# A change to a kernel

A Trainium2 kernel in raw Bass. Each change is traced through the code before it is run; then its result is given, and at the end why.

## The inputs

The reference program's inputs, by name, type and shape:

~~~text
x: float32 [2, 2048, 512]
ctx_1024: float32 [2, 128, 512]
L0_xattn_Wq: float32 [512, 512]
L0_xattn_bq: float32 [512]
L0_xattn_Wk: float32 [512, 512]
L0_xattn_bk: float32 [512]
L0_xattn_Wv: float32 [512, 512]
L0_xattn_bv: float32 [512]
L0_xattn_Wo: float32 [512, 512]
L0_xattn_bo: float32 [512]
L0_ffn_router_w: float32 [16, 512]
L0_ffn_correction_bias: float32 [16]
L0_ffn_gate_w: float32 [16, 512, 128]
L0_ffn_up_w: float32 [16, 512, 128]
L0_ffn_down_w: float32 [16, 128, 512]
L0_ffn_shared_gate_w: float32 [1024, 512]
L0_ffn_shared_up_w: float32 [1024, 512]
L0_ffn_shared_down_w: float32 [512, 1024]
~~~

## The kernel

This version passes the check below. Parts that the changes do not touch are left out, as marked.

~~~python
from contextlib import ExitStack
import numpy as np
import concourse.bass as bass
from concourse import mybir
F32 = mybir.dt.float32
F16 = mybir.dt.float16
ALU = mybir.AluOpType
ACT = mybir.ActivationFunctionType
AX_X = mybir.AxisListType.X
P = 128
B, L, D = 2, 2048, 512
M = 128
TOP_K = int(2 * np.log(L))
E, H = 16, 128
GROUPS, PER_GROUP, TOP_GROUPS, TOP_E = 4, 4, 2, 4
HS = 1024
SH = HS // H
KC = D // P
S = B * L
T = S // P
# ... lines 21 to 28 left out
NP = S * TOP_E
BLOCKS = (NP + E * (P - 1)) // P
COLUMNS = BLOCKS + BLOCKS % 2
UNROLLED = 8
LOOPED = BLOCKS // UNROLLED - 1
WITH = 2
FIRST = 5
SPLIT = E // (FIRST - WITH)
# ... lines 37 to 47 left out
LAST = range(FIRST * SH, S // BLK * SH)
# ... lines 49 to 88 left out
def build(nc, x, ctxT, wk, wqT, wv, wo, biases, bo, cb, routerT, gu_w, dn_w, const, const_r, out):
    with ExitStack() as ctx:
        def sem(name):
            return ctx.enter_context(nc.semaphore(name))
        KB = 1024
        R1, R2, R3 = 48 * KB, 96 * KB, 65280
        arena = ctx.enter_context(nc.sbuf_tensor("arena", [P, (R1 + R2 + R3) // 4], F32))
        def view(offset, shape, dt=F32):
            n = int(np.prod(shape))
            v = arena[:, offset // 4:(offset + n * (2 if dt == F16 else 4)) // 4]
            if dt != F32:
                v = v.bitcast(dt)
            if len(shape) == 2:
                v = v.rearrange("p (a b) -> p a b", a=shape[0])
            elif len(shape) == 3:
                v = v.rearrange("p (a b c) -> p a b c", a=shape[0], b=shape[1])
            return v
# ... lines 106 to 110 left out
        gu_hi_s, gu_lo_s = view(0, [SH, 2 * D], F16), view(16 * KB, [SH, 2 * D], F16)
        dn_hi_s, dn_lo_s = view(32 * KB, [SH, D], F16), view(40 * KB, [SH, D], F16)
# ... lines 113 to 117 left out
        xtb_c = view(o + 80 * KB, [2, 2 * KC, BLK], F16)
        gu_hi_r, gu_lo_r = view(o, [E, 2 * D], F16), view(o + 32 * KB, [E, 2 * D], F16)
        dn_hi_r, dn_lo_r = view(o + 64 * KB, [E, D], F16), view(o + 80 * KB, [E, D], F16)
        o1 = R1 + R2
        vo = view(o1 + 10368, [B, D])
        st = [view(o1 + 14464, [BLK]), view(o1 + 16512, [BLK])]
        s_silu, s_h = view(o1, [BLK]), view(o1 + 2 * KB, [BLK])
        s_hb = view(o1 + 4 * KB, [2, 2, BLK], F16)
        scores = view(o1 + 8 * KB, [T * E])
        xtb_p = arena[:, (o1 + 10368) // 4:(o1 + 10368 + 32 * KB) // 4].bitcast(F16).rearrange(
            "p (j r) -> p j r", j=2)[:, :, 0:2 * KC * BLK].rearrange("p j (n q) -> p j n q", n=2 * KC)
        o2 = o1 + 18560
        pt = [view(o2, [PTW]), view(o1, [PTW])]
        c_sb, c_t = view(o2 + 9216, [C_T]), view(o2 + 16 * KB, [NA * P])
        hi16 = [view(o2, [TB, D], F16), view(o2 + 32 * KB, [TB, D], F16)]
        lo16 = [view(o2 + 4 * KB, [TB, D], F16), view(o + 76 * KB, [TB, D], F16)]
        biased, tmp, cnt, slot = (view(o2 + 2 * KB * i, [T * E]) for i in range(4))
        xg = view(o2, [4, 2 * D], F16)
        counted = view(o1 + 8 * KB, [COLUMNS])
        router_rows = view(o2 + 8 * KB, [2 * KC, BLK], F16)
        x1b = view(o2 + 16 * KB, [TB, D])
        row_at = [o + 80 * KB, o2 + 16 * KB]
        row_c, row_k = ([view(v + KB * i, [NA * CW]) for v in row_at] for i in range(2))
        row_l = [view(v + 2 * KB, [NA * (CW + 1)]) for v in row_at]
        bo_sb = view(o2 + 12 * KB, [D])
        o3 = o2 + 24 * KB
        xn = view(o3, [TB, D])
        g_sb = view(o3 + 8 * KB, [KC, B * M])
        stage_gu = [view(8 * KB, [2 * D]), view(44 * KB, [2 * D]), view(o + 64 * KB, [2 * D]), view(o + 70 * KB, [2 * D])]
        stage_dn = [view(36 * KB, [D]), view(38 * KB, [D]), view(o + 68 * KB, [D]), view(o + 74 * KB, [D])]
        stage_r = [view(o3, [3 * D]), view(o3 + 6 * KB, [3 * D])]
        top8 = view(o + 89 * KB, [T, 8])
        top8_at = view(o + 90 * KB, [T, 8], mybir.dt.uint32)
        top8_e = view(o + 91 * KB, [T, 8])
        picked = [view(o + 92 * KB + KB * i, [T * E], F16) for i in range(TOP_E)]
        hot_row = [view(o2 + KB * i, [TOP_E, P], F16) for i in range(4)]
# ... lines 154 to 159 stand in the diff
        ybuf = [view(o + 8 * KB * r, [TOP_E, D]) for r in range(RING)]
        old = [view(o + 8 * KB * (RING + k), [TB, D]) for k in range(FIRST)]
        x1_end = {FIRST: x1b, **{k: view(o + 8 * KB * (RING + k - 1), [TB, D]) for k in range(FIRST + 1, NB)}}
        o4 = o3 + 12 * KB
        small = view(o4, [(R1 + R2 + R3 - o4) // 4])
        at = [0]
        def little(n, dt=F32):
            words = n if dt != F16 else (n + 1) // 2
            v = small[:, at[0]:at[0] + words]
            at[0] += words
            assert at[0] <= (R1 + R2 + R3 - o4) // 4
            return v if dt == F32 else v.bitcast(dt)
        I32 = mybir.dt.int32
        blocks_e = little(COLUMNS + 8, I32)
        chosen_after = little((T + 1) * E, F16)
        chosen = chosen_after[:, E:]
        bias_sb = little(3 * KC)
        bqk = little(B)
        id16 = little(P, F16)
        early = little(2 * TB * E)
        rt32 = little(KC * E)
        rt_hi, rt_lo = (little(KC * E, F16).rearrange("p (k e) -> p k e", k=KC) for _ in range(2))
        cb_sb = little(E)
        cr_sb = little(R_END)
        tri16, ones16 = little(P, F16), little(P, F16)
        stats = little(TB * 6).rearrange("p (t s) -> p t s", t=TB)
        by_block = view(o1 + 9216, [6 * NB, TB])
# ... lines 187 to 204 left out
        pair_row = little(NP // P, F16)
        places16 = little(COLUMNS, F16)
        token_id = little(T)
        token_now = little(8, I32)
        load_e, nblk, first_a, first_b, last_blk = (early[:, E * i:E * i + E] for i in range(5))
        bank = [ctx.enter_context(nc.psum_tensor(f"bank{i}", [P, 512], F32)) for i in range(8)]
        bank16 = [bk[:, :].bitcast(F16) for bk in bank]
        pt_dram = nc.dram_tensor("pt_dram", [B, P, PTW], F32)
        g_dram = nc.dram_tensor("g_dram", [B, M + L], F32)
        xr_dram = nc.dram_tensor("xr_dram", [S, 2 * D], F16)
        x1_dram = nc.dram_tensor("x1_dram", [S, D], F32)
        x1s_dram = nc.dram_tensor("x1s_dram", [FIRST, P, TB, D], F32)
        y_dram = nc.dram_tensor("y_dram", [BLOCKS * P, D], F32)
        x_rows = x.rearrange("(q t p) d -> q p t d", t=TB, p=P)
        xr_rows = xr_dram.rearrange("(q t p) d -> q p t d", t=TB, p=P)
# ... lines 220 to 223 left out
        def only(v, i, *rest):
            v = v[(slice(None), bass.ds(i, 1)) + rest]
# ... lines 226 to 229 left out
        def item(d, i):
            d = d[bass.ds(i, 1)]
# ... lines 232 to 234 left out
        def skewed(b, start, pitch, first, end):
            return bass.AP(pt_dram, b * P * PTW + start + first, [[pitch, P], [1, end - first]])
# ... lines 237 to 255 left out
        s_xbo = sem("x_plus_bo")
        s_st = [sem("circulant_in0"), sem("circulant_in1")]
        s_at, s_x1, s_bn = sem("attention_done"), sem("x1_ready"), sem("bn_stats_done")
        s_mv, s_rstd = sem("moments_ready"), sem("rstd_ready")
        s_xn0, s_hi0, s_lo0 = sem("block0_xn2_ready"), sem("block0_hi_ready"), sem("block0_lo_ready")
        s_var2, s_std2, s_xn2 = sem("var2_ready"), sem("std2_ready"), sem("xn2_ready")
        s_hi, s_lo = sem("xn2_hi_ready"), sem("xn2_lo_ready")
        s_tp2 = sem("xn2_turned")
        s_lg, s_lgs = sem("logits_done"), sem("logits_saved")
        s_x1w = sem("x1_written")
        s_xrw = [sem("xr_written0"), sem("xr_written1")]
        s_stage = [sem(f"stage_in{i}") for i in range(4)]
        s_stage_r = [sem("routed_stage_in0"), sem("routed_stage_in1")]
        s_whi, s_wlo = sem("shared_w_hi"), sem("shared_w_lo")
        s_wrd_r = sem("routed_w_read")
        s_whi_r, s_wlo_r = sem("routed_w_hi"), sem("routed_w_lo")
        s_rt = sem("router_split")
        s_sig, s_chosen, s_rank = sem("scores_ready"), sem("chosen_ready"), sem("ranks_done")
        s_expert, s_picked = sem("block_experts_ready"), sem("picked_used")
        s_hot, s_hot_used, s_tok = sem("one_hot_ready"), sem("one_hot_used"), sem("tokens_ready")
        s_token_now = sem("tokens_copied")
        s_ids = sem("token_ids_ready")
        s_dve = sem("dve_step")
        s_xt, s_x1i = sem("xt_in"), sem("x1_in")
# ... lines 280 to 286 stand in the diff
        s_rhh, s_rhl = sem("routed_h_hi"), sem("routed_h_lo")
        s_rd, s_ye = sem("routed_down"), sem("y_saved")
        s_yw = [sem(f"y_written{r}") for r in range(4)]
        s_yg = [sem(f"y_gathered{r}") for r in range(RING)]
        s_old = [sem(f"x1s_in{k}") for k in range(FIRST)]
        s_x1e = [sem(f"x1_in_late{k}") for k in range(NB - FIRST - 1)]
        s_cmb = sem("result_added")
        s_fin = sem("last_down_done")
        s_out = sem("out_written")
        turns = []
        for k, olds in enumerate(OLD):
            turns += [(FIRST + k, m) for m in range(sum(OLD[:k]), sum(OLD[:k + 1]))]
            turns += [(FIRST + k, (FIRST + k) * TB + t) for t in range(TB)]
        of_block = [[n for n, (k, m) in enumerate(turns) if k == FIRST + b] for b in range(len(OLD))]
        def result(m):
            return old[m // TB][:, m % TB, :] if m < FIRST * TB else x1_end[m // TB][:, m % TB, :]
        block = ctx.enter_context(nc.Block())
        PARTS = ((0, 0), (0, 1), (1, 0))
# ... lines 305 to 310 stand in the diff
            engine.wait_ge(s_const, 16)
        @block.sync
        def _(sp):
            sp.dma_start(ctx_sb, ctxT).then_inc(s_kw, 16)
            sp.dma_start(wk_sb[:, 0:KC // 2, :], wk[:, 0:KC // 2, :]).then_inc(s_kw, 16)
            sp.dma_start(bias_sb, biases).then_inc(s_kw, 16)
            sp.dma_start(wk_sb[:, KC // 2:KC, :], wk[:, KC // 2:KC, :]).then_inc(s_kw2, 16)
            for q in range(NB):
                sp.dma_start(x_sb[:, TB * q:TB * q + TB, :], x_rows[q]).then_inc(s_x[q], 16)
                if q == 0:
                    sp.dma_start(wq_sb, wqT).then_inc(s_qw, 16)
                    sp.dma_start(c_sb[:, 0:C_J0], const[:, 0:C_J0]).then_inc(s_const, 16)
                if q == 3:
                    sp.dma_start(wv_sb, wv).then_inc(s_vw, 16)
                    sp.dma_start(wo_sb, wo).then_inc(s_ow, 16)
                    sp.dma_start(c_sb[:, C_J0:C_T], const[:, C_J0:C_T]).then_inc(s_tables, 16)
                    sp.dma_start(c_t, const[:, C_T:C_END]).then_inc(s_tables, 16)
                    sp.dma_start(bo_sb, bo).then_inc(s_misc, 16)
                    sp.dma_start(rt32, routerT).then_inc(s_misc, 16)
                    sp.dma_start(cb_sb, cb).then_inc(s_misc, 16)
                    sp.dma_start(cr_sb, const_r).then_inc(s_misc, 16)
            def skew_early(b):
                sp.wait_ge(s_pt_sb, 4 * b + 3)
                sp.dma_start(pt_dram[b][:, M:M + EARLY], pt[b][:, M:M + EARLY]).then_inc(s_ptw[b], 16)
# ... lines 335 to 360 left out
            def circulant(k, j):
                sp.dma_start(st[j], bass.AP(g_dram, (k // (NB // B)) * (M + L) + k % (NB // B) * BLK + 1, [[1, P], [1, BLK]])
# ... lines 363 to 374 left out
            def turned(k, dst):
                sp.wait_ge(s_xrw[k % 2], 32 * (k // 2 + 1))
                return sp.dma_start_transpose(dst, xr_dram[k * BLK:(k + 1) * BLK, :])
            def for_router(k):
                sp.wait_ge(s_lg, k)
                turned(k, router_rows).then_inc(s_tp2, 16)
            def turned_in(k, dst):
                sp.wait_ge(s_xt, 16 * k)
                turned(k, dst).then_inc(s_xt, 16)
# ... lines 384 to 388 left out
            def routed_weights(n, j):
                if not isinstance(n, int) or n >= 2:
                    sp.wait_ge(s_wlo_r, n - 1)
                sp.dma_start(stage_r[j][:, 0:2 * D], item3(gu_w, SH + n)).then_inc(s_stage_r[j], 16)
                sp.dma_start(stage_r[j][:, 2 * D:3 * D], item3(dn_w, SH + n)).then_inc(s_stage_r[j], 16)
            def item3(d, i):
                return d[bass.ds(i, 1)].rearrange("a p n -> (a p) n")
# ... lines 396 to 437 left out
                    turned_in(WITH, xtb_p[:, 0, :, :])
            sp.wait_ge(s_lo, NB - 1)
            sp.wait_ge(s_xrw[1], 16 * NB)
            for n in range(2):
                routed_weights(n, n)
            x1s_out(1)
            sp.wait_ge(s_lg, NB)
            turned_in(WITH + 1, xtb_p[:, 1, :, :])
            sp.wait_ge(s_x1sw, 16 * 2)
            sp.wait_ge(s_x1w, 16 * NB)
            x1_in(2)
            def later_turned_in(k):
                turned_in(k, xtb_p[:, (k - WITH) % 2, :, :])
            def next_x1_in(k):
                sp.wait_ge(s_x1sw, 16 * (k + 1))
                x1_in(k + 1)
            for n in range(2, E):
                routed_weights(n, n % 2)
                if n in (9, 13):
                    k = 2 if n == 9 else 3
                    x1s_out(k)
                    next_x1_in(k)
                    later_turned_in(k + 2)
# ... lines 461 to 478 stand in the diff
                sp.wait_ge(s_yw[r], written(r))
            for k in range(FIRST):
                sp.dma_start(old[k], x1s_dram[k]).then_inc(s_old[k], 16)
            for k in range(FIRST + 1, NB):
                sp.dma_start(x1_end[k], x1_rows[k]).then_inc(s_x1e[k - FIRST - 1], 16)
            def result_out(m):
                sp.dma_start(out_tiles[m], result(m)).then_inc(s_out, 16)
            for b in range(NB - FIRST):
                for n in of_block[b][:OLD[b]]:
                    sp.wait_ge(s_cmb, TOP_E * (n + 1))
                    result_out(turns[n][1])
                for t in range(TB):
                    sp.wait_ge(s_x1s, TB * (FIRST + b) + t + 1)
                    result_out((FIRST + b) * TB + t)
                if b + 2 < NB - FIRST:
                    later_turned_in(FIRST + b + 2)
            sp.wait_ge(s_out, 16 * T)
        @block.tensor
        def _(pe):
            mm, turn = nc.tensor.matmul, nc.tensor.transpose
            def project(dst, lhs, rhs):
                for k in range(KC):
                    last = mm(dst, lhs(k), rhs(k), start=(k == 0), stop=(k == KC - 1))
                last.then_inc(s_mm, 1)
            def turn_first(q):
                for p, t in enumerate(ORDER):
# ... lines 505 to 511 left out
                    for k in range(KC):
                        last = turn(bank[t][:, k * P:k * P + P], xn[:, t, k * P:k * P + P], c_sb[:, C_ID:C_ID + P])
                    last.then_inc(s_tp, 1)
            def correlate(q):
# ... lines 516 to 519 left out
                for k in range(KC):
                    last = mm(bank[4 + q % 2][:, :], g_sb[:, k, b * M:b * M + M], xnT[q % 2][:, k, :],
# ... lines 522 to 525 left out
            def skewed_sums(b, dst, tiles):
                for a in tiles:
                    mm(dst[:, 2 * a:2 * a + 2], skew_c[b][:, a * P:a * P + P], c_sb[:, C_ONES:C_ONES + 2],
                       start=True, stop=False)
                    last = mm(dst[:, 2 * a:2 * a + 2], skew_d[b][:, a * P:a * P + P],
# ... lines 531 to 541 left out
            def even_parts(b):
                pe.wait_ge(s_u_sb, 3 * (b + 1))
                e = bank[7][:, 0:2 * NA].rearrange("p (v a) -> p v a", v=2)
                mm(e, c_sb[:, C_ID:C_ID + P], sums, start=True, stop=False)
                mm(e, c_sb[:, C_J0:C_J0 + P], mirrored[:, :, 0:NA], start=False, stop=False)
                mm(e, c_sb[:, C_J1:C_J1 + P], mirrored[:, :, 1:NA + 1], start=False, stop=True).then_inc(s_ev, 1)
            def mean_correlation(b):
                pe.wait_ge(s_ev_sb, 3 * (b + 1))
                m = bank[7][0:NA, 64:64 + P]
                mm(m, even_s, c_sb[:, C_IS:C_IS + P], start=True, stop=False)
                for a in range(NA):
                    last = mm(m, even_w[:, NA - a:2 * NA - a], c_t[:, a * P:a * P + P],
                              start=False, stop=(a == NA - 1))
                last.then_inc(s_mT, 1)
            def spread_total(b, dst):
                pe.wait_ge(s_exp, b + 1)
                mm(dst, ones_row[0:1, :], total[0:1, :], start=True, stop=True).then_inc(s_total, 1)
            def attention(n, t, b):
                mm(bank[b][:, :], st[n % 2][:, t * P:t * P + P], vo[:, n // HALF, :], start=True, stop=True
                   ).then_inc(s_at, 1)
            pe.wait_ge(s_kw, 48)
            for k in range(KC):
                if k == KC // 2:
                    pe.wait_ge(s_kw2, 16)
                for c in range(KC):
                    last = mm(bank[c][:, 0:M], wk_sb[:, k, c * P:c * P + P], column(ctx_sb, k, 0),
# ... lines 568 to 571 left out
            for k in range(KC):
                last = mm(bank[7][:, 2 * M:2 * M + 1], column(kT, k, 0), bias_sb[:, k:k + 1],
# ... lines 574 to 596 left out
            for k in range(KC):
                last = mm(bank[0][:, 0:1], column(kT, k, 1), bias_sb[:, k:k + 1], start=(k == 0), stop=(k == KC - 1))
# ... lines 599 to 623 left out
            for t, b in enumerate((6, 7, 0, 1)):
# ... lines 625 to 639 left out
            for t, b in enumerate((6, 7, 0, 1)):
# ... lines 641 to 646 left out
            def logits(n, rows):
                for t in range(TB):
                    for m, (xv, wp, c) in enumerate((xv, wp, c) for xv, wp in PARTS for c in range(KC)):
                        last = mm(bank[7][:, 256 + t * E:256 + t * E + E], rows[:, xv * KC + c, t * P:t * P + P],
                                  (rt_hi, rt_lo)[wp][:, c, :], start=(m == 0), stop=(m == 3 * KC - 1))
                last.then_inc(s_lg, 1)
            def shared_half(g, half):
                k, c = g // SH, g % SH
                xt = (xtb_c if k < WITH else xtb_p)[:, k % 2, :, :]
                for n, (xv, wp, kc) in enumerate((xv, wp, kc) for xv, wp in PARTS for kc in range(KC)):
                    at = kc * 2 * H + half * H
                    last = mm(bank[half][:, :], (gu_hi_s, gu_lo_s)[wp][:, c, at:at + H], xt[:, xv * KC + kc, :],
                              start=(n == 0), stop=(n == 3 * KC - 1))
                last.then_inc((s_sg, s_su)[half], 1)
            def shared_down(g):
                c = g % SH
                pe.wait_ge(s_shl, g + 1)
                if c == 0:
                    pe.wait_ge(s_x1s, g // SH * TB)
                for t in range(TB):
                    for n, (hv, wp) in enumerate(PARTS):
                        last = mm(bank[2 + t][:, :], s_hb[:, g % 2, hv, t * P:t * P + P], (dn_hi_s, dn_lo_s)[wp][:, c, :],
                                  start=(c == 0 and n == 0), stop=(c == SH - 1 and n == 2))
                last.then_inc(s_sd, 1)
            def places():
                pe.wait_ge(s_chosen, 1)
                mm(bank[6][:, :], tri16, chosen, start=True, stop=False)
                for t in range(T - 1, 1, -1):
                    mm(bank[6][:, t * E:T * E], ones16, chosen[:, 0:(T - t) * E], start=False, stop=False,
                       skip_group_check=True)
                mm(bank[6][:, :], ones16, chosen_after[:, 0:T * E], start=False, stop=True)
                for t in range(T):
                    last = mm(bank[7][:, 0:E], ones16, chosen[:, t * E:t * E + E], start=(t == 0), stop=(t == T - 1))
                last.then_inc(s_rank, 1)
            def tokens(tiles):
                for t in range(*tiles):
                    pe.wait_ge(s_hot, t + 1)
                    for i in range(TOP_E):
                        last = mm(bank[6][:, 0:COLUMNS], hot_row[t % 4][:, i, :], hot_blk[t % 4][:, i, :],
# ... lines 686 to 692 left out
            for g in range(FIRST * SH):
                k, c = g // SH, g % SH
                if c == 0:
                    pe.wait_ge(s_xt, 16 * (k + 1))
                if g < SH:
# ... lines 698 to 727 left out
                    tokens(HOT[g - 1])
                if g:
                    shared_down(g - 1)
                if g == 1:
                    mean_correlation(1)
                if g == 4:
                    pe.wait_ge(s_lgs, 2)
                    spread_total(1, bank[7][:, 200:201])
                if g in ROUTE:
                    n = ROUTE[g]
                    pe.wait_ge(s_lgs, n)
                    if n == 1:
                        pe.wait_ge(s_mT_sb, 2)
                    if n == 2:
                        pe.wait_ge(s_inv, 2)
                    if n < 2:
                        pe.wait_ge(s_xt, 16 * (n + 1))
                        logits(n, xtb_c[:, n, :, :])
                    else:
                        pe.wait_ge(s_tp2, 16 * (n - 1))
                        logits(n, router_rows)
            def experts(at):
                return nc.values_load_multi_w_load_instructions(
# ... lines 751 to 771 stand in the diff
            def turn_h(s):
                j = s % 2
                pe.wait_ge(s_rhl, s + 1)
                if s >= 2:
                    pe.wait_ge(s_hte, s - 1)
                else:
                    pe.wait_ge(s_x1s, (FIRST - 1) * TB + j + 3)
                for v in range(2):
                    last = turn(bank16[4 + j][:, v * P:v * P + P], r_hb[:, j, v, :], id16)
                last.then_inc(s_ht, 1)
            def down(s, e):
                j = s % 2
                pe.wait_ge(s_hte, s + 1)
                if s >= 2:
                    pe.wait_ge(s_ye, s - 1)
                for n, (hv, wp) in enumerate(PARTS):
                    last = mm(bank[6 + j][:, :], r_hT[:, j, hv, :], only((dn_hi_r, dn_lo_r)[wp], e),
                              start=(n == 0), stop=(n == 2))
                last.then_inc(s_rd, 1)
            pe.wait_ge(s_whi_r, E)
            pe.wait_ge(s_wlo_r, E)
            pe.wait_ge(s_ss, FIRST * SH)
            turn_rows(0)
            pe.wait_ge(s_sh32, FIRST * SH)
            turn_rows(1)
            shared_down(FIRST * SH - 1)
            pe.wait_ge(s_expert, 1)
# ... lines 799 to 805 stand in the diff
                if s % 8 == 5 and s + 3 < BLOCKS:
                    of.update(enumerate(experts(s + 3), s + 3))
                if s < BLOCKS:
                    turn_h(s)
                if s:
                    down(s - 1, of[s - 1])
            def gate_up_at(n):
                k, c = n // SH, n % SH
                xt = xtb_p[:, (k - WITH) % 2, :, :]
                if c == 0:
                    pe.wait_ge(s_xt, 16 * (k + 1))
                for g, (s_done, s_used) in enumerate(((s_sg, s_ss), (s_su, s_sh32))):
                    pe.wait_ge(s_used, n - 1)
                    for m, (xv, wp, kc) in enumerate((xv, wp, kc) for xv, wp in PARTS for kc in range(KC)):
                        at = kc * 2 * H + g * H
                        last = mm(bank[GATE_UP[n % 2][g]][:, :], (gu_hi_s, gu_lo_s)[wp][:, c, at:at + H],
                                  xt[:, xv * KC + kc, :], start=(m == 0), stop=(m == 3 * KC - 1))
                    last.then_inc(s_done, 1)
            def down_at(n):
                k, c = n // SH, n % SH
                pe.wait_ge(s_shl, n + 1)
                if c == 0:
                    pe.wait_ge(s_x1s, k * TB)
                for t in range(TB):
                    for m, (hv, wp) in enumerate(PARTS):
                        last = mm(bank[2 + t][:, :], s_hb[:, n % 2, hv, t * P:t * P + P], (dn_hi_s, dn_lo_s)[wp][:, c, :],
                                  start=(c == 0 and m == 0), stop=(c == SH - 1 and m == 2))
                    if n == LAST[-1]:
# ... lines 834 to 840 stand in the diff
            for n in LAST:
                down_at(n)
                if n + 2 in LAST:
                    gate_up_at(n + 2)
        @block.scalar
        def _(act):
            A = nc.scalar.activation
            def save_pt(q):
                b, n = q // HALF, q % HALF
                act.wait_ge(s_pt, q + 1)
                src, bias = bank[4 + q % 2], bqk[:, b:b + 1]
                if n == 0:
                    A(pt[b][:, M + L:PTW], src[:, 0:M], ACT.Identity, bias=bias)
                if n == 3:
                    A(pt[b][:, 0:M], src[:, BLK - M:BLK], ACT.Identity, bias=bias)
                A(pt[b][:, M + n * BLK:M + (n + 1) * BLK], src[:, :], ACT.Identity, bias=bias).then_inc(s_pt_sb, 1)
            def first_std(q):
                act.wait_ge(s_var, q + 1)
                A(std8[q], var8[q], ACT.Sqrt).then_inc(s_std, 1)
            def normalise(q):
                act.wait_ge(s_nmr, q + 1)
                for t in (2, 3):
                    if q:
                        act.wait_ge(s_tp, (q - 1) * TB + TURN_AT[t] + 1)
                    A(xn[:, t, :], x_sb[:, q * TB + t, :], ACT.Identity, bias=nmr8[q][:, t:t + 1],
                      scale=rstd8[q][:, t:t + 1]).then_inc(s_xna, 1)
            def save_turned(q):
                if q >= 2:
                    act.wait_ge(s_pt, q - 1)
                for p, t in enumerate(ORDER):
# ... lines 871 to 873 left out
            def save_columns(dst, c, b, src, bias):
                if bias is None:
                    op = A(dst[:, c, b * M:b * M + M], src, ACT.Copy)
                else:
                    op = A(dst[:, c, b * M:b * M + M], src, ACT.Identity, bias=bias_sb[:, bias * KC + c:bias * KC + c + 1])
# ... lines 879 to 944 left out
            def save_logits(k):
                act.wait_ge(s_lg, k + 1)
                dst = early if k < 2 else scores
                A(dst[:, k * TB * E:k * TB * E + TB * E], bank[7][:, 256:256 + TB * E], ACT.Copy).then_inc(s_lgs, 1)
# ... lines 949 to 984 left out
            def h_hi(g):
                act.wait_ge(s_sh32, g + 1)
                if g >= 2:
                    act.wait_ge(s_sd, g - 1)
# ... lines 989 to 997 left out
            for g in range(FIRST * SH):
                if g - 1 in ROUTE:
                    save_logits(ROUTE[g - 1])
                if g == 2 * SH:
                    for src in (early, scores[:, 2 * TB * E:]):
                        at_col = 0 if src is early else 2 * TB * E
# ... lines 1004 to 1030 left out
            def silu_hi(s, n):
                j = n % 2
                act.wait_ge(s_rg, s + 1)
                if not isinstance(s, int) or s >= 2:
# ... lines 1035 to 1037 left out
                if not isinstance(s, int) or s >= 2:
                    act.wait_ge(s_ht, s - 1)
                A(r_hb[:, j, 0, :], r_h[:, j, :], ACT.Copy).then_inc(s_rhh, 1)
            def save_y(s, n, before):
                act.wait_ge(s_rd, s + 1)
                if not isinstance(before, int) or before:
# ... lines 1044 to 1046 left out
            for s in range(UNROLLED):
# ... lines 1048 to 1050 left out
            with act.Fori(1, LOOPED + 1) as i:
                for n in range(UNROLLED):
                    silu_hi(UNROLLED * i + n + 1, n + 1)
                    save_y(UNROLLED * i + n - 1, n + 7, UNROLLED // 4 * i + (n - 1) // 4)
            for s in range(UNROLLED * (LOOPED + 1), BLOCKS + 1):
                if s + 1 < BLOCKS:
# ... lines 1057 to 1066 left out
        def _(dve):
# ... lines 1068 to 1151 left out
            V.tensor_copy(id16, c_sb[:, C_ID:C_ID + P]).then_inc(s_rt, 1)
# ... lines 1153 to 1168 left out
            def x1_tile(n, t, b):
# ... lines 1170 to 1175 left out
                settled(dve)
                dve.wait_ge(s_x1, m + 1)
                V.bn_stats(stats[:, t, :], xr).then_inc(s_bn, 1)
            def x1_moments(n):
                settled(dve)
# ... lines 1181 to 1185 left out
            def second_normalise(n):
                dst, s_done = (xn, s_xn2) if n else (xn_b0, s_xn0)
# ... lines 1188 to 1197 left out
                for t in range(TB):
                    V.tensor_scalar(dst[:, t, :], x_sb[:, n * TB + t, :], mv[:, t, 0:1], rstd[:, t:t + 1],
# ... lines 1200 to 1209 left out
            def shared_sum(k):
                dve.wait_ge(s_sd, SH * (k + 1))
# ... lines 1212 to 1223 left out
            for t, b in enumerate((6, 7, 0, 1)):
# ... lines 1225 to 1232 left out
            for t, b in enumerate((6, 7, 0, 1)):
# ... lines 1234 to 1238 left out
            def chunk(g):
# ... lines 1240 to 1265 left out
                if g % SH == 0 and g:
                    shared_sum(g // SH - 1)
            for g in range(2 * SH):
# ... lines 1269 to 1271 left out
            chunk(2 * SH)
# ... lines 1273 to 1341 left out
            src, dst = first_a, first_b
            for d in (1, 2, 4, 8):
                link.start(V.tensor_copy(dst[:, 0:d], src[:, 0:d]))
                link.done(V.tensor_tensor(dst[:, d:E], src[:, d:E], src[:, 0:E - d], ALU.add))
                src, dst = dst, src
# ... lines 1347 to 1359 left out
            link.start(V.tensor_copy(row_of, pair_slot))
            link.done(V.scalar_tensor_tensor(pair_row, pair_blk, -float(P), pair_slot, ALU.mult, ALU.add))
            row3 = pair_row.rearrange("p (i t) -> p i t", i=TOP_E)
            for g, of_chunk in HOT.items():
                chunk(g)
                for t in range(*of_chunk):
                    q = t % 4
                    if t >= 4:
                        dve.wait_ge(s_hot_used, t - 3)
                    V.tensor_tensor(hot_row[q], places16[:, 0:P].unsqueeze(1).broadcast_to([P, TOP_E, P]),
                                    row3[:, :, t:t + 1].broadcast_to([P, TOP_E, P]), ALU.is_equal)
                    for e in range(TOP_E):
                        last = V.tensor_scalar(hot_blk[q][:, e, :], places16, pair_blk[:, t + e * T:t + e * T + 1],
                                               token_id[:, t:t + 1], ALU.is_equal, ALU.mult)
                    last.then_inc(s_hot, 1)
            chunk(38)
            dve.wait_ge(s_hot_used, T)
            V.tensor_scalar(token_of, bank[6][:, 0:COLUMNS], ID_MID, None, ALU.add).then_inc(s_tok, 1)
            link.done(V.memset(counted, 0.0))
            for e in range(E - 1):
                link.done(V.scalar_tensor_tensor(counted, cr_sb[:, R_BLK:R_BLK + COLUMNS], last_blk[:, e:e + 1],
                                                 counted, ALU.is_ge, ALU.add))
            link.start(V.memset(blocks_e[:, COLUMNS:COLUMNS + 8], 0))
# ... lines 1383 to 1393 stand in the diff
                dve.wait_ge(s_rs, s + 1)
                if not isinstance(s, int) or s >= 2:
                    dve.wait_ge(s_rhh, s - 1)
                    dve.wait_ge(s_rhl, s - 1)
                V.scalar_tensor_tensor(r_h[:, j, :], bank[2 + j][:, H:2 * H], 1.0 / WS, r_silu[:, j, :], ALU.mult, ALU.mult
                                       ).then_inc(s_rh, 1)
                dve.wait_ge(s_rhh, s + 1)
                V.tensor_tensor(r_hb[:, j, 1, :], r_h[:, j, :], r_hb[:, j, 0, :], ALU.subtract).then_inc(s_rhl, 1)
            def save_h(s, n):
                j = n % 2
                dve.wait_ge(s_ht, s + 1)
                if not isinstance(s, int) or s >= 2:
                    dve.wait_ge(s_rd, s - 1)
# ... lines 1407 to 1427 stand in the diff
            def combine(n):
                k, m = turns[n]
                dve.wait_ge(s_yg[n % RING], 16 * TOP_E * (n // RING + 1))
                if m < FIRST * TB:
                    dve.wait_ge(s_old[m // TB], 16)
                elif k == FIRST:
                    dve.wait_ge(s_x1i, 16 * (k + 1))
                else:
                    dve.wait_ge(s_x1e[k - FIRST - 1], 16)
                acc = result(m)
                for e in range(TOP_E):
                    if e:
                        dve.wait_ge(s_cmb, TOP_E * n + e)
                    w = pair_w[:, m + e * T:m + e * T + 1]
                    V.scalar_tensor_tensor(acc, ybuf[n % RING][:, e, :], w, acc, ALU.mult, ALU.add).then_inc(s_cmb, 1)
            def hidden_at(n):
                dve.wait_ge(s_ss, n + 1)
                dve.wait_ge(s_su, n + 1)
                dve.wait_ge(s_shh, n)
                dve.wait_ge(s_shl, n)
                V.scalar_tensor_tensor(s_h, bank[GATE_UP[n % 2][1]][:, :], 1.0 / WS, s_silu, ALU.mult, ALU.mult
                                       ).then_inc(s_sh32, 1)
                dve.wait_ge(s_shh, n + 1)
                V.tensor_tensor(s_hb[:, n % 2, 1, :], s_h, s_hb[:, n % 2, 0, :], ALU.subtract).then_inc(s_shl, 1)
            def sum_at(k):
                dve.wait_ge(s_cmb, TOP_E * (of_block[k - FIRST][-1] + 1))
                if k < NB - 1:
                    dve.wait_ge(s_sd, SH * (k + 1))
# ... lines 1456 to 1460 left out
            for n in LAST:
                k, c = n // SH, n % SH
                hidden_at(n)
                if c == 0 and k > FIRST:
                    sum_at(k - 1)
                mine = of_block[k - FIRST]
                for p in range(c * len(mine) // SH, (c + 1) * len(mine) // SH):
# ... lines 1468 to 1470 left out
        def _(pool):
# ... lines 1472 to 1499 left out
                shared_weights_in(n)
            for q in range(4, NB):
                add_bo(q)
            pool.wait_ge(s_pt, NB)
            for n in range(4, 6):
                shared_weights_in(n)
            second_norm_lo(1, 1)
            for n in range(6, SH):
                pool.wait_ge(s_wlo, n - 1)
                shared_weights_in(n)
            for n in range(2, NB):
                second_norm_lo(n, n % 2)
            def routed_weights_lo(n, j):
                pool.wait_ge(s_whi_r, n + 1)
                pool.tensor_tensor(only(gu_lo_r, n), stage_r[j][:, 0:2 * D], only(gu_hi_r, n), ALU.subtract)
                pool.tensor_tensor(only(dn_lo_r, n), stage_r[j][:, 2 * D:3 * D], only(dn_hi_r, n), ALU.subtract
                                   ).then_inc(s_wlo_r, 1)
            for first in (0, E // 2):
                if first:
                    pool.wait_ge(s_picked, 1)
                with pool.Fori(first // 2, (first + E // 2) // 2) as i:
                    for j in range(2):
                        routed_weights_lo(2 * i + j, j)
# ... lines 1523 to 1545 stand in the diff
            for n, (k, m) in enumerate(turns):
                if n >= RING:
                    pool.wait_ge(s_cmb, TOP_E * (n - RING + 1))
                for e in range(TOP_E):
                    pool.indirect_dma_start(
                        out=ybuf[n % RING][:, e, :], out_offset=None, in_=y_dram[:, :],
                        in_offset=bass.IndirectOffsetOnAxis(ap=row_of[:, e * T + m:e * T + m + 1], axis=0)
                    ).then_inc(s_yg[n % RING], 16)
def kernel(x, ctx_1024, L0_xattn_Wq, L0_xattn_bq, L0_xattn_Wk, L0_xattn_bk, L0_xattn_Wv, L0_xattn_bv,
           L0_xattn_Wo, L0_xattn_bo, L0_ffn_router_w, L0_ffn_correction_bias, L0_ffn_gate_w, L0_ffn_up_w,
           L0_ffn_down_w, L0_ffn_shared_gate_w, L0_ffn_shared_up_w, L0_ffn_shared_down_w):
    import concourse.bacc as bacc
    from concourse.bass_utils import run_bass_kernel_spmd
    def chunks(w):
        w = np.asarray(w)
        return np.ascontiguousarray(w.reshape(-1, P, w.shape[-1]).transpose(1, 0, 2))
    def columns(v):
        return np.asarray(v).reshape(-1, P).T
    def rows(v):
        return np.ascontiguousarray(np.broadcast_to(np.asarray(v)[None, :], (P, len(v))))
    ctx = np.asarray(ctx_1024)[:, ::-1, :].reshape(B * M, D)
    gate = np.concatenate([np.asarray(L0_ffn_shared_gate_w).reshape(SH, H, D).transpose(0, 2, 1),
                           np.asarray(L0_ffn_gate_w)])
    up = np.concatenate([np.asarray(L0_ffn_shared_up_w).reshape(SH, H, D).transpose(0, 2, 1),
                         np.asarray(L0_ffn_up_w)])
    gu = np.concatenate([gate, up], axis=2).reshape(SH + E, KC, P, 2 * H).transpose(0, 2, 1, 3)
    dn = np.concatenate([np.asarray(L0_ffn_shared_down_w).T.reshape(SH, H, D), np.asarray(L0_ffn_down_w)])
    const, const_r = constants()
    arrays = {
# ... lines 1575 to 1578 left out
        "biases": np.ascontiguousarray(np.concatenate(
            [columns(L0_xattn_bq), columns(L0_xattn_bk), columns(L0_xattn_bv)], axis=1)),
        "bo": rows(L0_xattn_bo), "cb": rows(L0_ffn_correction_bias),
        "routerT": np.ascontiguousarray(chunks(np.asarray(L0_ffn_router_w).T).reshape(P, KC * E)),
        "gu_w": np.ascontiguousarray(gu.reshape(SH + E, P, 2 * D)),
# ... lines 1584 to 1592 left out
~~~

## The check

Each version is built for the chip and then run in the instruction-level simulator with its race detector on. The run must end, and the outputs must be finite and agree with the reference within bounds. A version can fail by a data race, a semaphore race, a deadlock, NaN or inf, wrong values, a read of memory that it has not written, or a refusal by the build. The simulator fills memory that was never written with NaN and refuses most reads of bytes that still belong to an earlier tile.

## Change 1, to the kernel above

~~~diff
--- before.py
+++ after.py
@@ -154,6 +154,8 @@
         hot_blk = [view(o2 + 4 * KB + 2 * COLUMNS * TOP_E * i, [TOP_E, COLUMNS], F16) for i in range(3)]
         hot_blk.append(view(o1 + 8 * KB, [TOP_E, COLUMNS], F16))
         xgT = view(o3, [2, 2 * KC, P], F16)
+        xd = [xg[:, 3, :], view(o1 + 4 * KB, [2 * D], F16)]
+        xdT = [view(v, [2 * KC, P], F16) for v in (o1 + 8 * KB, o1 + 6 * KB)]
         y_sb = [view(v, [D]) for v in (o1, o3 + 4 * KB, o3 + 6 * KB, o1 + 2 * KB)]
         r_silu, r_h = view(o3 + 8 * KB, [2, P]), view(o3 + 9 * KB, [2, P])
         r_hb, r_hT = view(o3 + 10 * KB, [2, 2, H], F16), view(o3 + 11 * KB, [2, 2, P], F16)
@@ -280,7 +282,8 @@
         s_sg, s_su, s_ss, s_sh32 = sem("shared_gate"), sem("shared_up"), sem("shared_silu"), sem("shared_h32")
         s_shh, s_shl, s_sd = sem("shared_h_hi"), sem("shared_h_lo"), sem("shared_down")
         s_x1s, s_x1sw = sem("x1s_ready"), sem("x1s_written")
-        s_xg = [sem(f"rows_gathered{r}") for r in range(4)]
+        s_xg = [sem(f"rows_gathered{r}") for r in range(3)]
+        s_xd, s_dt = ([sem(f"fourth_rows_{n}{h}") for h in range(2)] for n in ("gathered", "turned"))
         s_tx, s_txe = sem("rows_turned"), sem("turned_rows_saved")
         s_rg, s_rs, s_rh = sem("routed_gate_up"), sem("routed_silu"), sem("routed_h32")
         s_ht, s_hte = sem("routed_h_turned"), sem("routed_h_turned_saved")
@@ -305,6 +308,8 @@
         GATE_UP = ((0, 1), (6, 7))
         def stage_of(n):
             return n % 2 if n < TB else 2 + n % 2
+        def on_tensor(s):
+            return 3 * (s // 4) + s % 4
         def written(r):
             return 16 * len(range(r, BLOCKS, 4))
         def settled(engine):
@@ -461,18 +466,40 @@
             def y_out(s, r):
                 sp.wait_ge(s_ye, s + 1)
                 sp.dma_start(item(y_tiles, s), y_sb[r]).then_inc(s_yw[r], 16)
+            def turn_fourth(g, h):
+                settled(sp)
+                sp.wait_ge(s_xd[h], 16 * (g // 2 + 1))
+                if g >= 2:
+                    sp.wait_ge(s_rg, 4 * g - 4)
+                sp.dma_start_transpose(xdT[h], xd[h]).then_inc(s_dt[h], 16)
+            sp.wait_ge(s_expert, 1)
+            turn_fourth(0, 0)
+            sp.wait_ge(s_sd, FIRST * SH)
+            turn_fourth(1, 1)
             for s in range(UNROLLED):
                 y_out(s, s % 4)
                 if s == 3:
                     x1s_out(FIRST - 1)
+                    turn_fourth(2, 0)
+                if s == 5:
                     later_turned_in(FIRST + 1)
                 if s == 7:
                     next_x1_in(FIRST - 1)
-            with sp.Fori(1, LOOPED + 1) as i:
+                    turn_fourth(3, 1)
+            with sp.Fori(1, LOOPED) as i:
                 for n in range(UNROLLED):
                     y_out(UNROLLED * i + n, n % 4)
-            for s in range(UNROLLED * (LOOPED + 1), BLOCKS):
+                    if n % 4 == 3:
+                        h = n // 4
+                        gathered, used = sp.to_reg(16 * i + 32), sp.to_reg(UNROLLED * i + 4 * h + 4)
+                        settled(sp)
+                        sp.wait_ge(s_xd[h], gathered)
+                        sp.wait_ge(s_rg, used)
+                        sp.dma_start_transpose(xdT[h], xd[h]).then_inc(s_dt[h], 16)
+            for s in range(UNROLLED * LOOPED, BLOCKS):
                 y_out(s, s % 4)
+                if s % 4 == 3 and s + 8 < BLOCKS:
+                    turn_fourth(s // 4 + 2, s // 4 % 2)
             sp.wait_ge(s_rd, BLOCKS)
             sp.wait_ge(s_x1sw, 16 * FIRST)
             for r in range(4):
@@ -751,21 +778,27 @@
                     blocks_e[0:1, bass.ds(at, 8)], engines=[mybir.EngineType.PE], min_val=0, max_val=E - 1,
                     skip_runtime_bounds_check_because="VectorE counts at most E - 1 experts before a block")[1]
             def turn_rows(s):
+                p = on_tensor(s)
                 pe.wait_ge(s_xg[s % 4], 16 * (s // 4 + 1))
-                if s >= 2:
-                    pe.wait_ge(s_txe, s - 1)
+                if p >= 2:
+                    pe.wait_ge(s_txe, p - 1)
                 for n in range(2 * KC):
-                    last = turn(bank16[s % 2][:, n * P:n * P + P], xg[:, s % 4, n * P:n * P + P], id16)
+                    last = turn(bank16[p % 2][:, n * P:n * P + P], xg[:, s % 4, n * P:n * P + P], id16)
                 last.then_inc(s_tx, 1)
             def gate_up(s, e):
-                j = s % 2
-                pe.wait_ge(s_txe, s + 1)
+                j, p = s % 2, on_tensor(s)
+                if s % 4 == 3:
+                    rows = xdT[s // 4 % 2]
+                    pe.wait_ge(s_dt[s // 4 % 2], 16 * (s // 8 + 1))
+                else:
+                    rows = xgT[:, p % 2, :, :]
+                    pe.wait_ge(s_txe, p + 1)
                 if s >= 2:
                     pe.wait_ge(s_rh, s - 1)
                 else:
                     pe.wait_ge(s_x1s, (FIRST - 1) * TB + j + 1)
                 for n, (xv, wp, kc) in enumerate((xv, wp, kc) for xv, wp in PARTS for kc in range(KC)):
-                    last = mm(bank[2 + j][:, 0:2 * H], xgT[:, j, xv * KC + kc, :],
+                    last = mm(bank[2 + j][:, 0:2 * H], rows[:, xv * KC + kc, :],
                               only((gu_hi_r, gu_lo_r)[wp], e, slice(kc * 2 * H, (kc + 1) * 2 * H)),
                               start=(n == 0), stop=(n == 3 * KC - 1))
                 last.then_inc(s_rg, 1)
@@ -799,7 +832,7 @@
             of = {s: e for s, e in enumerate(experts(0))}
             gate_up(0, of[0])
             for s in range(BLOCKS + 1):
-                if s + 2 < BLOCKS:
+                if s + 2 < BLOCKS and (s + 2) % 4 != 3:
                     turn_rows(s + 2)
                 if s + 1 < BLOCKS:
                     gate_up(s + 1, of[s + 1])
@@ -834,7 +867,7 @@
                         last.then_inc(s_fin, 1)
                 if n < LAST[-1]:
                     last.then_inc(s_sd, 1)
-            pe.wait_ge(s_txe, BLOCKS)
+            pe.wait_ge(s_txe, on_tensor(BLOCKS - 1) + 1)
             gate_up_at(LAST[0])
             pe.wait_ge(s_ye, BLOCKS)
             gate_up_at(LAST[1])
@@ -1383,11 +1416,11 @@
             link.done(V.tensor_copy(blocks_e[:, 0:COLUMNS], counted))
             V.engine_nop().then_inc(s_expert, 1)
             chunk(39)
-            def save_rows(s, n):
-                j = n % 2
-                dve.wait_ge(s_tx, s + 1)
-                if not isinstance(s, int) or s >= 2:
-                    dve.wait_ge(s_rg, s - 1)
+            def save_rows(s, n, p):
+                j = on_tensor(n) % 2
+                dve.wait_ge(s_tx, p + 1)
+                if not isinstance(s, int) or s >= 4 or n == 2:
+                    dve.wait_ge(s_rg, s - (1 if n % 4 == 2 else 2))
                 V.tensor_copy(xgT[:, j, :, :], bank16[j].rearrange("p (n q) -> p n q", n=2 * KC)).then_inc(s_txe, 1)
             def hidden(s, n):
                 j = n % 2
@@ -1407,21 +1440,23 @@
                 V.tensor_copy(r_hT[:, j, :, :], bank16[4 + j][:, 0:2 * P].rearrange("p (v q) -> p v q", v=2)
                               ).then_inc(s_hte, 1)
             for s in range(2):
-                save_rows(s, s)
+                save_rows(s, s, s)
             shared_sum(FIRST - 1)
             hidden(0, 0)
             for s in range(UNROLLED):
-                save_rows(s + 2, s)
+                if (s + 2) % 4 != 3:
+                    save_rows(s + 2, s + 2, on_tensor(s + 2))
                 hidden(s + 1, s + 1)
                 save_h(s, s)
             with dve.Fori(1, LOOPED + 1) as i:
                 for n in range(UNROLLED):
-                    save_rows(UNROLLED * i + n + 2, n)
+                    if (n + 2) % 4 != 3:
+                        save_rows(UNROLLED * i + n + 2, n + 2, 6 * i + on_tensor(n + 2))
                     hidden(UNROLLED * i + n + 1, n + 1)
                     save_h(UNROLLED * i + n, n)
             for s in range(UNROLLED * (LOOPED + 1), BLOCKS):
-                if s + 2 < BLOCKS:
-                    save_rows(s + 2, s)
+                if s + 2 < BLOCKS and (s + 2) % 4 != 3:
+                    save_rows(s + 2, s + 2, on_tensor(s + 2))
                 if s + 1 < BLOCKS:
                     hidden(s + 1, s + 1)
                 save_h(s, s)
@@ -1523,23 +1558,43 @@
             pool.wait_ge(s_tok, 1)
             def copy_tokens(s, r):
                 pool.tensor_copy(token_now[:, r:r + 1], token_of[:, bass.ds(s, 1)]).then_inc(s_token_now, 1)
-            def gather(s, r):
-                if not isinstance(s, int) or s >= 4:
-                    pool.wait_ge(s_tx, s - 3)
-                pool.wait_ge(s_token_now, s + 1)
-                if not isinstance(s, int) or s + 1 < BLOCKS:
-                    copy_tokens(s + 1, (r + 1) % 8)
+            def gather(s, r, at, dst, done, following):
+                pool.wait_ge(s_token_now, at + 1)
+                if following is not None:
+                    copy_tokens(following, (r + 1) % 8)
                 pool.indirect_dma_start(
-                    out=xg[:, r % 4, :], out_offset=None, in_=xr_dram[:, :],
-                    in_offset=bass.IndirectOffsetOnAxis(ap=token_now[:, r:r + 1], axis=0)).then_inc(s_xg[r % 4], 16)
-            copy_tokens(0, 0)
-            for s in range(UNROLLED):
-                gather(s, s)
+                    out=dst, out_offset=None, in_=xr_dram[:, :],
+                    in_offset=bass.IndirectOffsetOnAxis(ap=token_now[:, r:r + 1], axis=0)).then_inc(done, 16)
+            IN_EIGHT = (3, 0, 1, 2, 7, 4, 5, 6)
+            order = [s for g in range(0, BLOCKS, 4) for s in (g + 3, g, g + 1, g + 2) if s < BLOCKS]
+            def gather_known(at):
+                s = order[at]
+                if s % 4 == 3:
+                    dst, done = xd[s // 4 % 2], s_xd[s // 4 % 2]
+                    if s == 7:
+                        pool.wait_ge(s_sd, FIRST * SH)
+                    if s > 7:
+                        pool.wait_ge(s_dt[s // 4 % 2], 16 * (s // 8))
+                else:
+                    dst, done = xg[:, s % 4, :], s_xg[s % 4]
+                    if s >= 4:
+                        pool.wait_ge(s_tx, on_tensor(s) - 2)
+                gather(s, at % 8, at, dst, done, order[at + 1] if at + 1 < BLOCKS else None)
+            copy_tokens(order[0], 0)
+            for at in range(UNROLLED):
+                gather_known(at)
             with pool.Fori(1, LOOPED + 1) as i:
-                for r in range(UNROLLED):
-                    gather(UNROLLED * i + r, r)
-            for s in range(UNROLLED * (LOOPED + 1), BLOCKS):
-                gather(s, s % 8)
+                for r, n in enumerate(IN_EIGHT):
+                    if n % 4 == 3:
+                        dst, done = xd[n // 4], s_xd[n // 4]
+                        pool.wait_ge(s_dt[n // 4], 16 * i)
+                    else:
+                        dst, done = xg[:, n % 4, :], s_xg[n % 4]
+                        pool.wait_ge(s_tx, 6 * i + on_tensor(n) - 2)
+                    after = UNROLLED * i + IN_EIGHT[r + 1] if r < 7 else UNROLLED * i + UNROLLED + IN_EIGHT[0]
+                    gather(UNROLLED * i + n, r, UNROLLED * i + r, dst, done, after)
+            for at in range(UNROLLED * (LOOPED + 1), BLOCKS):
+                gather_known(at)
             for r in range(4):
                 pool.wait_ge(s_yw[r], written(r))
             pool.wait_ge(s_rd, BLOCKS)
~~~

### Trace

1. The diff, in order.
- Views: `xd[0]` is `xg[:, 3, :]` and `xd[1]` is o1+4..6 KB. `xdT[0]` is o1+8..10 KB and `xdT[1]` is o1+6..8 KB.
- Semaphores: `s_xg` shrinks to 3; `s_xd[2]` and `s_dt[2]` are new.
- `on_tensor(s)` numbers the blocks PE still transposes.
- sync: `turn_fourth` issues DMA transposes between the `y_out` calls; `later_turned_in(FIRST + 1)` moves to s == 5; the loop ends one trip earlier.
- tensor: `turn_rows` uses index p, `gate_up` takes `xdT` for every fourth block, and the final `s_txe` wait changes.
- vector: `save_rows(s, n, p)` has new waits and skips fourth blocks.
- gpsimd: the gather order becomes 3, 0, 1, 2, 7, 4, 5, 6, with new waits, and the `token_now` ring is indexed by position.

2. Counts. NP = 16384, and (16384 + 2032) // 128 gives BLOCKS = 143, COLUMNS = 144, LOOPED = 16. Looped blocks are 8..135 and the tail is 136..142. Fourth blocks 3..139 number 35, so PE keeps 108. `on_tensor(142) + 1` = 105 + 2 + 1 = 108, which matches.

3. Do the new views hit live bytes? `s_hb[:, 0]` is o1+4..6 KB and `s_hb[:, 1]` is o1+6..8 KB. Gather 7 and `turn_fourth(1, 1)` both follow `wait_ge(s_sd, FIRST * SH)`, so `shared_down(39)` has read them. `hot_blk[3]` and `counted` lie in `xdT[0]`, whose first write follows `wait_ge(s_expert, 1)`; VectorE reaches that increment after `s_hot_used` and after copying `counted`. `xtb_p` begins at o1+10368, above 10240. At the end, chunk 40 rewrites `s_hb[:, 0]` only after `gate_up_at(40)`, which PE issues after block 135's matmuls. These bytes are covered.

4. Is the transpose operand legal? Dtype is 2 bytes, there are 128 partitions, the destination is in SBUF and the queue is SP. The output [P, 8, 128] matches what `turn` plus `save_rows` made. The Trainium skill's DMA page restricts the destination to SBUF and names no such limit for the source. Nothing printed refuses it.

5. SP counts. In trip i with n = 3, the group is 2i+2: `16 * i + 32` = 16(g//2+1), and 8i+4 = 4g−4. With n = 7, g = 2i+3 and the value is 8i+8. i = 15 ends at g = 33; the tail at s = 131 issues g = 34, and s = 135 fails `s + 8 < BLOCKS`. PE's last waits are 16·18 for block 139 and 16·17 for block 135; 18 and 17 transposes are issued. The `s_rg` wait frees `xdT[h]` from group g−2.

6. Can PE, SP and Pool block each other? Group 2 is issued after y 3 and needs gather 11; that needs `s_dt[0] >= 16`, already issued as group 0. Block 11 is needed by PE at trip 10, while y 3 needs only trip 4. Trip i repeats this with the same slack. The prologue needs gathers 3 and 7, `s_tok`, `s_expert` and `s_sd` 40; `shared_down(39)` precedes PE's wait on `s_expert`. No cycle appears.

7. `save_rows` waits. For s = 4, p = 3 replaces p = 1 (block 1): `s_rg >= 2` suffices. For s = 5, p = 4 replaces block 2: `s_rg >= 3`. For s = 6, p = 5 replaces block 4: `s_rg >= 5`. In the loop 6i is even, so the slots agree; `s_tx` for block 8i+8 is 6i+7, as wanted. PSUM banks 0 and 1 follow p % 2 on both sides, and `turn_rows` waits `s_txe >= p - 1`.

8. Gather destinations. Block 4 waits `s_tx >= 1` (block 0 turned); block 8i waits 6i−2, which covers block 8i−4, p = 6i−3. `xd[h]` reuse waits on the previous transpose through `s_dt[h]`. `s_xd[0]` cannot be raised by gather 11 before gather 3's count was consumed. Positions at 136..142 are 139, 136, 137, 138, 140, 141, 142, and the last loop trip copies token column 139. All agree.

9. `token_now` is the remaining ring. `copy_tokens(following, (r + 1) % 8)` writes the slot whose last reader was the gather seven positions earlier. Before the change, gather s waited `s_tx >= s - 3`, so gather s−4 and all earlier ones had completed through PE, covering s−7. Does the new order keep that?

10. Position 7 (block 6): the wait is `s_tx >= 5 - 2` = 3, meaning blocks 0, 1, 2 were turned. The copy for `order[8]` = 11 then writes slot 0. Slot 0 was the index of gather 3, which signals `s_xd[0]`. PE does not wait for block 3 before `turn_rows(2)`: that happens in trip 0, and `gate_up(3)` comes in trip 2. Pool's own wait on `s_dt[0]` stands at position 8, after this copy. The `s_sd` wait before gather 7 does not name gather 3's semaphore, `s_xd[0]`.

11. A middle trip, i = 5. Position 43 (block 42) waits `s_tx >= 30`, covering block 38. It then copies column 47 into slot 4, last read by position 36, gather of block 39 (h = 1). The wait `s_dt[1] >= 80` comes at position 44. `s_dt[0] >= 80` at position 40 covers block 35 only. PE waits for block 39 in trip 38, but block 38 was turned in trip 36. No semaphore path from gather 39 to the copy exists.

12. Do the other slots hold? Position 8i+1 (block 8i) writes slot 2, last read by gather 8i−7, covered by block 8i−6 having been turned. Only slots 0 and 4, the fourth blocks, lost cover.

13. Could queue order close it? Gather 3 was issued before gathers 0, 1, 2 on the same queue, but the Trainium skill's DMA page says two DMAs through one engine or queue are not ordered and that the completion semaphore is the ordering available. The doubt left is whether the index operand counts as read by the Pool instruction at issue, since software generates these descriptors; in that case program order might cover it. The printed lines do not settle how that read is recorded.

14. Weighing. Counts, banks, `xd` and `xdT` lifetimes and progress all close. The fault left is the unordered pair on `token_now`: a Pool copy into slot 0 or 4 against the index read of a fourth-block gather whose completion Pool has not yet observed, met first at position 7. The forecast is a data race, with the index-read timing as the main reason it might pass.

Verdict before the run: it fails with a data race (chance of passing: 45 in 100).

### Result

The version passed the check. It also gave the right result on a Trainium2 chip.

## Why change 1 passed

A near version deadlocked:

~~~text
DeadlockException: Deadlock detected!
simulate(): machine quiescent with 6 timeline(s) still parked — deadlock:
  The program has branches, so an instruction said to be still to come may never run.
  Core 0: SP is stuck at I-403 (EventSemaphore, just before kernel.py:498): fourth_rows_gathered1 (Sem210) is 272 and must be >= 288. Everything found on this core that adds to it has run; PL I-21554 (DMACopy, kernel.py:1563) is the last in program order.
[cut]
~~~

From that version to this one:

~~~diff
--- before.py
+++ after.py
@@ -487,5 +487,5 @@
                     next_x1_in(FIRST - 1)
                     turn_fourth(3, 1)
-            with sp.Fori(1, LOOPED + 1) as i:
+            with sp.Fori(1, LOOPED) as i:
                 for n in range(UNROLLED):
                     y_out(UNROLLED * i + n, n % 4)
@@ -497,6 +497,8 @@
                         sp.wait_ge(s_rg, used)
                         sp.dma_start_transpose(xdT[h], xd[h]).then_inc(s_dt[h], 16)
-            for s in range(UNROLLED * (LOOPED + 1), BLOCKS):
+            for s in range(UNROLLED * LOOPED, BLOCKS):
                 y_out(s, s % 4)
+                if s % 4 == 3 and s + 8 < BLOCKS:
+                    turn_fourth(s // 4 + 2, s // 4 % 2)
             sp.wait_ge(s_rd, BLOCKS)
             sp.wait_ge(s_x1sw, 16 * FIRST)
~~~

The tightest place is the number of fourth-row transposes on SP. Blocks 7, 15, ..., 135 give `xd[1]` 17 gathers, so `s_xd[1]` ends at 16·17 = 272. Blocks 3, ..., 139 give `xd[0]` 18, ending at 288.

The near version ran `sp.Fori(1, LOOPED + 1)` with LOOPED = 16. At i = 16, n = 7 its `gathered` is 16·16 + 32 = 288 on `s_xd[1]`, a gather that no block supplies. The message reports exactly that: `fourth_rows_gathered1` is 272 and must be >= 288, with nothing left to add to it. The rule comes from the code and the message: a wait may not exceed all the increments issued.

Here `sp.Fori(1, LOOPED)` ends at i = 15, which transposes groups 32 and 33. In the tail, `if s % 4 == 3 and s + 8 < BLOCKS` issues group 34 at s = 131 and refuses s = 135, since 143 < 143 is false. PE then waits for at most 18 and 17 transposes, all issued.

The reuse of `token_now` also passed.

The trace in hindsight. The slots and waits counted in steps 9, 10 and 12 are right as counts; the error is in step 11's conclusion, which "lost cover" in step 12 shares, and in step 14. Step 11 says "No semaphore path from gather 39 to the copy exists", but `s_tx >= 30` carries PE's wait for gather 38, which Pool issued after gather 39 on the same queue. Step 13 asked whether queue order could close it, and left open when the index operand counts as read. Step 14 and the verdict then forecast a data race on that pair, and the run reported none.

The printed code offers another argument, by Pool order. `gather` runs `pool.wait_ge(s_token_now, at + 1)`, then `copy_tokens`, then the DMA. Position 1's copy is issued after gather 3's DMA; position 2 waits for it with `s_token_now >= 3`. The Trainium skill's GPSIMD page has Q7 cores generating the descriptors, each core finishing its share of one instruction before the next, and completion needing all eight. If the index is read in that work, it is over well before position 7 rewrites slot 0. How the checker records that read is not shown.

Step 5 counted correctly and closed the near version's deadlock.

To carry over. When gathers through a ring of index slots are reordered, look, before each slot is rewritten, for a wait on the gather's own completion or on the full count of a later gather of the same queue. When transposes are issued ahead in a loop, count the last trip's wait against all increments issued.
